# A change to a kernel

A Trainium2 kernel in raw Bass. Each change is traced through the code before it is run; then its result is given, and at the end why.

## The inputs

From the reference program:

~~~python
kernel_name = 'mk_prb_d1_jaxref_r4_3f738c'
~~~

The reference program's inputs, by name, type and shape:

~~~text
L0_attn_hidden_states: float32 [2, 1024, 1024]
L0_attn_q_weight: float32 [1024, 1024]
L0_attn_q_scale: float32 [1024]
L0_attn_k_weight: float32 [256, 1024]
L0_attn_k_scale: float32 [256]
L0_attn_v_weight: float32 [256, 1024]
L0_attn_v_scale: float32 [256]
L0_attn_o_weight: float32 [1024, 1024]
L0_attn_o_scale: float32 [1024]
L0_ffn_gate_w: int32 [1024, 3584]
L0_ffn_gate_z: int32 [8, 3584]
L0_ffn_gate_s: float32 [8, 3584]
L0_ffn_up_w: int32 [1024, 3584]
L0_ffn_up_z: int32 [8, 3584]
L0_ffn_up_s: float32 [8, 3584]
L0_ffn_down_w: int32 [3584, 1024]
L0_ffn_down_z: int32 [28, 1024]
L0_ffn_down_s: float32 [28, 1024]
~~~

## The kernel

This version passes the check below. Parts that the changes do not touch are left out, as marked.

~~~python
import concourse.bass as bass
from concourse import mybir
from contextlib import ExitStack
P = 128
T, H = 2048, 1024
S = 1024
KT = H // P
I = 3584
IT = I // P
PAIRS = IT // 2
D = 32
FQ, FK = 8, 2
NC = T // 512
# ... lines 14 to 19 left out
UNITS, STEPS = 32, 512
# ... lines 21 to 28 left out
def round_of(u, kt):
    return 8 * u + kt
# ... lines 31 to 40 left out
OUTPUTS = 2 * 2 * FQ
# ... lines 42 to 58 left out
def block_visit(k):
    hf, j = k // HALF_BLOCKS, k % HALF_BLOCKS
    if j < IT:
        return gu_visit(hf, j, KT - 1)
# ... lines 63 to 76 left out
def layer_kernel(nc, x, wq, sq, wk, sk, wv, sv, wo, so, gw, gz, gs, uw, uz, us, dw, dz, ds, out, zscr, wscr, yscr, kscr, vscr, rscr):
# ... lines 78 to 83 left out
    with ctx:
# ... lines 85 to 88 left out
        xT = sb("xT", [P, 2, 2, KT, S], f16)
# ... lines 90 to 96 left out
        def x_tile(i):
            c, j = i // 4, i % 4
            return x_all[:, c // 2, 4 * j:4 * j + 4, 256 * (c % 2):256 * (c % 2) + 256]
        def quarters(v):
            return v.rearrange("p (n c) -> p n c", n=4)
        wraw = view(zone_a, 32, 8192).rearrange("p (n c) -> p n c", n=8)
        wsg = view(zone_b, 24, 1024, f16).rearrange("p (n c) -> p n c", n=2)
        lst = view(zone_b, 28, 1024, f16).rearrange("p (n c) -> p n c", n=2)
        wT = view(zone_b, 32, 6144, f16).rearrange("p (k c) -> p k c", k=KT)
        hst = view(zone_b, 70, 1024, f16).rearrange("p (n c) -> p n c", n=2)
# ... lines 107 to 126 left out
        woT = view(zone_b, 20, 4096, f16).rearrange("p (k c) -> p k c", k=FQ)
        woraw = [view(zone_b, kb, 1024) for kb in (0, 12, 44, 48, 52, 12, 44, 8)]
        wosg = view(zone_b, 16, 1024, f16).rearrange("p (n c) -> p n c", n=2)
# ... lines 130 to 133 left out
        snat_g = snat[0:IT, :].rearrange("t (g c) -> t g c", g=KT)
        snat_u = snat[32:32 + IT, :].rearrange("t (g c) -> t g c", g=KT)
# ... lines 136 to 139 left out
        def x_half(hf):
            return xT[:, hf].rearrange("p h k t -> p (h k t)").bitcast(f32)
        znat = x_half(1)[0:IT, 0:3072].bitcast(i32)
        zf16 = x_half(1)[0:IT, 3072:4608].bitcast(f16)
# ... lines 144 to 150 left out
        id16 = sb("id16", [P, P], f16)
# ... lines 152 to 174 left out
        ps = ctx.enter_context(nc.psum_tensor("ps", [P, 8, 512], f32))
        def bank16(b):
            return ps[:, b, :].bitcast(f16)
        def turn_bank(i):
            return 2 if i in (1, 3) else 6
        def output_bank(n):
            return n % 4 if n < 12 else n % 6 if n < 36 else 3 + n % 3 if n < 46 else 6 + n % 2
        def output_before(n):
            same = [m for m in range(n) if output_bank(m) == output_bank(n)]
            return same[-1] if same else None
# ... lines 185 to 198 stand in the diff
        WSRC = [(wq, i * P) for i in range(FQ)] + [(wk, i * P) for i in range(FK)] + [(wv, i * P) for i in range(FK)]
        NW = len(WSRC)
        QKV = [10, 11] + list(range(10))
        def channels(c, p):
            return QKV[p] if c < NC - 1 else ([10, 11, 8, 9] + list(range(8)))[p]
# ... lines 204 to 216 left out
                engine.wait_ge(s["wT_out"], k + 1 if k < 7 else k // 2 + 4)
        def wait_low_parts(engine, n):
            engine.wait_ge(s["xlv_out"], min(n, 2) if n < 4 else 3)
            if n >= 3:
                engine.wait_ge(s["xl_out"], 1 if n < 5 else n - 3)
# ... lines 222 to 231 stand in the diff
                    sp.wait_ge(s["abs_done"], k - 7)
                src, w0 = WSRC[QKV[k]]
                sp.dma_start(wraw[:, k % 8, :], src[w0:w0 + P, :]).then_inc(s[f"w_in{k % 8}"], 16)
            load_x(0)
            for k in range(8):
                load_w(k)
            load_x(1)
            for k, (v, n, c0) in enumerate(((sq, FQ, 0), (sk, FK, 8), (sv, FK, 10), (so, FQ, 12))):
                sp.dma_start(spar[:, c0:c0 + n], v.rearrange("(t p) -> p t", p=P),
                             allow_slow_non_contiguous=True).then_inc(s["par_in"], 16)
            for k in range(8, NW):
                load_w(k)
            for m, zsrc in enumerate((gz, uz)):
                sp.dma_start(znat[:, m * 1024:(m + 1) * 1024].rearrange("t (g c) -> t g c", g=KT),
                             zsrc.rearrange("g (t c) -> t g c", c=P)).then_inc(s["znat_in"], 16)
# ... lines 247 to 256 stand in the diff
                    for h in range(4):
                        sp.dma_start(qst[buf][to:to + 32, h, :], qz[32 * h:32 * h + 32, g, part, c0:c0 + 512]
                                     ).then_inc(s[f"q_in{buf}"], 16)
            def load_k(g):
                for part, to in ((0, 0), (0, 32), (1, 64)):
                    sp.dma_start(kst[to:to + 32, g % 2, :], kscr[g // 4, part, 32 * (g % 4):32 * (g % 4) + 32, :]
                                 ).then_inc(s[f"k_in{g % 2}"], 16)
# ... lines 264 to 285 left out
                sp.wait_ge(s["rs_out"], 16 * (u + 1))
                for h in range(4):
                    sp.dma_start(den[32 * h:32 * h + 32, u % 2, :], rscr[u, 512 * h:512 * h + 512].partition_broadcast(32)
                                 ).then_inc(s[f"rb_in{u % 2}"], 16)
            sp.wait_ge(s["lq_ok"], 20)
# ... lines 291 to 303 stand in the diff
            sp.wait_ge(s["v_out"], 8)
            store_kv(1)
            def load_tables():
                sp.wait_ge(s["st_pe"], 32 * (UNITS - 2))
                sp.dma_start(snat_g, gs.rearrange("g (t c) -> t g c", c=P)).then_inc(s["snat_in"], 16)
                sp.dma_start(snat_u, us.rearrange("g (t c) -> t g c", c=P)).then_inc(s["snat_in"], 16)
                sp.dma_start(snat_d, ds).then_inc(s["snat_in"], 16)
            def load_wo(i):
                if i >= 4:
# ... lines 313 to 318 stand in the diff
                    sp.wait_ge(s[f"weights{n % 4}"], 16 * (n // 4))
                sp.dma_start(wscr[t, m, :, :], zscr[t, m, :].partition_broadcast(P)).then_inc(s[f"preset{n % 4}"], 16)
            sp.wait_ge(s["z_out"], 16)
            for e in range(STEPS):
                u, k = e // 16, e % 16
                if e % 9 == 0 and FIRST_WEIGHTS + e // 9 < TILES:
                    preset_weights(FIRST_WEIGHTS + e // 9)
                if u % 2 == 0 and k == 2 and u + 2 < UNITS:
                    if u:
                        sp.wait_ge(s["pv_pe"], round_of(u, 0))
# ... lines 329 to 343 left out
                if k == 14 and u + 3 < UNITS:
                    sp.wait_ge(s["st_pe"], 32 * u + 32)
                    load_q(u + 3)
                    if u % 2 == 1:
                        load_k(u // 2 + 2)
# ... lines 349 to 360 left out
            def store_y(n):
                ot, b, s2 = n % 16 // 2, n // 16, n % 2
                sp.wait_ge(s["acc_ok"], n + 1)
                sp.dma_start(yscr[ot, :, b * S + s2 * 512:b * S + s2 * 512 + 512], ro[:, n % 4, :]).then_inc(s[f"y_out{n % 4}"], 16)
# ... lines 365 to 371 left out
                sp.dma_start(rows(hf, n), rows_of(x, hf, n)).then_inc(s[f"xr_in{n % 2}"], 16)
            def store_rows(hf, n):
                sp.wait_ge(s["turn_ok"], 4 * (4 * hf + n) + 4)
                sp.dma_start(rows_of(out, hf, n), rows(hf, n)).then_inc(s["out_ok"], 16)
            def store_blocks(n):
# ... lines 377 to 382 stand in the diff
            sp.wait_ge(s["pv_pe"], round_of(UNITS - 1, 6) + 1)
            wait_sum(sp, UNITS - 1, 3, 0)
            load_wo(3)
            wait_sum(sp, UNITS - 1, 3, 1)
            load_wo(4)
# ... lines 388 to 394 stand in the diff
                    store_inverse(UNITS - 1)
                elif n == 4:
                    spread_inverse(UNITS - 1)
                elif n == 3:
                    sp.wait_ge(s["wosgn_ok"], 3)
                    sp.wait_ge(s["woabs_ok"], 3)
# ... lines 401 to 404 left out
                elif n == 12:
                    for j in range(4):
                        sp.wait_ge(s[f"weights{j}"], 16 * (TILES // 4))
                    sp.wait_ge(s["wosgn_ok"], 5)
                    sp.wait_ge(s["woabs_ok"], 5)
# ... lines 410 to 449 left out
        def _(pool):
            nc.gpsimd.memset(id32[:], 0.0).then_inc(s["ident"], 1)
            nc.gpsimd.memset(id16[:], 0.0).then_inc(s["ident"], 1)
            pool.wait_ge(s["ident"], 2)
            for m in (id32, id16):
# ... lines 455 to 458 left out
            def add_weights(n):
# ... lines 460 to 464 left out
                if m < 2:
                    src = (gw, uw)[m].rearrange("(g p) i -> p g i", p=P)[:, :, t * P:(t + 1) * P]
                    dst = wscr[t, m, :, :].rearrange("p (g c) -> p g c", g=KT)
# ... lines 468 to 470 left out
            def preset_first(n):
                t, m = n // 3, n % 3
                nc.gpsimd.dma_start(wscr[t, m, :, :], zscr[t, m, :].partition_broadcast(P)).then_inc(s[f"first{n % 4}"], 16)
            pool.wait_ge(s["z_out"], 16)
# ... lines 475 to 519 left out
            def split_hidden(hf, t):
                n = IT * hf + t
                pool.wait_ge(s["dve_ok"], gu_visit(hf, t, KT - 1) + 1)
# ... lines 523 to 525 left out
            def add_attention(hf, oh, s2):
                pool.wait_ge(s["act_ok"], dn_visit(hf, oh, IT - 1, s2) + 1)
                pool.wait_ge(s[f"y_in{2 * hf + oh}"], 16)
                to = sums(hf, oh)[:, 2 * s2, :]
                nc.gpsimd.tensor_tensor(to, to, sil[:, s2, :], add).then_inc(s["add_ok"], 1)
# ... lines 531 to 535 left out
                for oh in range(2):
                    for s2 in range(2):
                        add_attention(hf, oh, s2)
        @block.scalar
        def _(act):
# ... lines 541 to 548 stand in the diff
                act.wait_ge(s["xl_pe"], i + 1)
                A(xT[:, i // 8, 1, :, (i % 8) * P:(i % 8 + 1) * P], bank16(turn_bank(i) + 1).rearrange("p (k c) -> p k c", k=KT),
                  ACT.Copy).then_inc(s["xl_out"], 1)
            def signs(k):
                act.wait_ge(s[f"w_in{k % 8}"], 16 * (k // 8 + 1))
# ... lines 554 to 556 left out
            def evac_weights(k):
                f = QKV[k]
                assert not by_dve(k)
                act.wait_ge(s["wT_pe"], k + 1)
                A(wT[:, :, f * P:(f + 1) * P], bank16(4 + k % 2).rearrange("p (k c) -> p k c", k=KT),
                  ACT.Copy).then_inc(s["wT_out"], 1)
            def deviation(c):
                act.wait_ge(s["stat_ok"], c + 1)
# ... lines 565 to 572 stand in the diff
            A(cols(152, 1), id32[:, 0:1], ACT.Sqrt)
            signs(0)
            deviation(0)
            signs(1)
            evac_weights(0)
# ... lines 578 to 580 left out
            evac_high(0)
            high(2)
            evac_high(1)
            high(3)
            evac_high(2)
            evac_high(3)
            evac_low(2)
# ... lines 588 to 593 left out
            def evac_output(c, p):
# ... lines 595 to 603 left out
                A(output(p), ps[:, output_bank(n), :], ACT.Copy, scale=cc[:, channels(c, p):channels(c, p) + 1]).then_inc(s["y_ok"], 1)
            def mask_output(c, p):
                n = 12 * c + p
                if n >= 1:
                    act.wait_ge(s["r_ok"], n)
                act.wait_ge(s["y_ok"], n + 1)
                A(mask, output(p), ACT.Abs, scale=0.0).then_inc(s["mask_ok"], 1)
# ... lines 611 to 616 stand in the diff
                b, s2 = c // 2, c % 2
                for fv in range(2):
                    act.wait_ge(s["v_pe"], 2 * c + fv + 1)
                    src = ps[:, 6 + fv, :].rearrange("p (t g d) -> p g t d", t=4, g=4)
                    A(vz[:, b * 8 + fv * 4:b * 8 + fv * 4 + 4, 4 * s2:4 * s2 + 4, :], src, ACT.Copy,
                      scale=fac[:, 2:3]).then_inc(s["v_out"], 1)
            def exp_step(e):
                if e == 6:
                    act.wait_ge(s["kv_out"], 64)
                if e >= 8:
                    u, kt = (e - 8) // 16, (e - 8) % 16 // 2
                    act.wait_ge(s["pv_pe"], round_of(u, kt) + 1)
# ... lines 629 to 634 left out
            for c in range(NC):
                i = 4 * (c + 1)
                for p in range(12):
                    if (c, p) == (NC - 1, 11):
# ... lines 639 to 657 left out
                    if c + 1 < NC:
                        if p == 1:
                            deviation(c + 1)
                            if c + 2 == NC:
                                A(cols(152, 1), gam, ACT.Exp, scale=0.0)
                        elif p == 4:
                            high(i if c else i + 1)
# ... lines 665 to 684 stand in the diff
                act.wait_ge(s["pv_pe"], round_of(u, 7) + 1)
                if u >= 2:
                    act.wait_ge(s["ol_ok"], u - 1)
                A(num[:, u % 2, :], ps[:, 6, :], ACT.Copy).then_inc(s["ev_ok"], 1)
            def evacuate_sums(u):
# ... lines 690 to 692 left out
                A(den[:, u % 2, :], ps[:, 7, :], ACT.Copy).then_inc(s["evd_ok"], 1)
            def head_of(u):
                act.wait_ge(s["mu_ok"], u + 1)
                c0 = 512 * (u % 2)
                A(qz[:, u // 2, 0, c0:c0 + 512], num[:, u % 2, :], ACT.Copy).then_inc(s["oh_ok"], 1)
# ... lines 698 to 704 stand in the diff
                act.wait_ge(s["o_pe"], n + 1)
                if n >= 2:
                    act.wait_ge(s["acc_ok"], n - 1)
                act.wait_ge(s["co_ok"], wo_group(ot) + 1)
                A(yo2[:, n % 2, :], ps[:, attention_bank(n), :], ACT.Copy, scale=cc[:, ot + 12:ot + 13]).then_inc(s["yo_ok"], 1)
            exp_step(0)
            evac_output(NC - 1, 11)
            for e in range(STEPS):
# ... lines 713 to 715 left out
                if e == 0:
                    mask_output(NC - 1, 11)
                elif e in (5, 7):
                    head(NC - 1, 10 + (e - 5) // 2)
# ... lines 720 to 729 left out
            for n in range(OUTPUTS):
                if n % 2 == 1 and 2 <= (n + 3) // 2 < FQ:
# ... lines 732 to 740 left out
            def act_gate(hf, t, g):
# ... lines 742 to 744 left out
                if g < KT - 1:
# ... lines 746 to 765 left out
            for hf in range(HALVES):
                for j in range(PAIRS):
                    for g in range(KT):
# ... lines 769 to 775 left out
        def _(dve):
# ... lines 777 to 785 left out
            def moments(tiles):
                for i in tiles:
                    ch.inc(V.bn_stats(bn[:, i, 0:6], x_tile(i)[:, 0:2, :]))
                    ch.inc(V.bn_stats(bn[:, i, 6:12], x_tile(i)[:, 2:4, :]))
            def statistics(c):
# ... lines 791 to 794 left out
                b4 = slice(4 * c, 4 * c + 4)
                V.tensor_scalar(ve, mv[:, b4, 1], EPS, None, add).then_inc(s["stat_ok"], 1)
# ... lines 797 to 800 left out
            def inverse_deviation(c):
                dve.wait_ge(s["std_ok"], c + 1)
                if c > 0:
                    dve.wait_ge(s["norm_ok"], 4 * c)
# ... lines 805 to 814 left out
            def normalise(tiles):
                for i in tiles:
                    j = i % 4
                    V.tensor_scalar(x_tile(i), x_tile(i), mv[:, i, 0:1], rs[:, j:j + 1], sub, mult
                                    ).then_inc(s["norm_ok"], 1)
                for i in tiles:
                    dve.wait_ge(s["norm_ok"], i + 1)
# ... lines 822 to 828 stand in the diff
            for i in range(4):
                dve.wait_ge(s[f"x_first{i}"], 16)
                moments((i,))
            statistics(0)
            inverse_deviation(0)
            normalise((0, 1))
            normalise((2, 3))
            def place_low(i):
                dve.wait_ge(s["xl_pe"], i + 1)
                V.tensor_copy(xT[:, 0, 1, :, i * P:(i + 1) * P], bank16(turn_bank(i) + 1).rearrange("p (k c) -> p k c", k=KT)
                              ).then_inc(s["xlv_out"], 1)
            for i in range(3):
                low(i)
            place_low(0)
            low(3)
# ... lines 844 to 847 left out
            def place_weights(k):
                f = QKV[k]
                dve.wait_ge(s["wT_pe"], k + 1)
                V.tensor_copy(wT[:, :, f * P:(f + 1) * P], bank16(4 + k % 2).rearrange("p (k c) -> p k c", k=KT)
# ... lines 852 to 878 left out
            def negate_zeros():
                dve.wait_ge(s["znat_in"], 48)
                V.tensor_scalar(zf16, znat, -1.0, None, mult).then_inc(s["z_ok"], 1)
# ... lines 882 to 887 left out
            def clamp_output(c, p):
                n = 12 * c + p
                dve.wait_ge(s["y_ok"], n + 1)
# ... lines 891 to 897 left out
                V.copy_predicated(output(p), mask.bitcast(i32), clamped).then_inc(s["r_ok"], 1)
            def guard_output(c, p):
                clamp_output(c, p)
                keep_numbers(c, p)
# ... lines 902 to 907 stand in the diff
            def row_max(i):
                u = i // 16
                if i % 16 == 0 and u >= 2:
                    dve.wait_ge(s["top_ok"], u - 1)
# ... lines 912 to 927 left out
            for c in range(NC):
                i = 4 * (c + 1)
                for p in range(12):
                    if c + 1 < NC:
                        if p == 0:
                            dve.wait_ge(s[f"x_in{c + 1}"], 64)
# ... lines 934 to 939 left out
                        elif p == 2:
                            inverse_deviation(c + 1)
                            normalise((i, i + 1))
                        elif p == 3:
# ... lines 944 to 951 stand in the diff
                            top_max(0)
                    if (c, p) == (3, 9):
                        split_rows(0)
                    if (c, p) == (NC - 1, 11):
# ... lines 956 to 964 left out
                if c + 1 < NC:
# ... lines 966 to 979 left out
            def table_sizes():
                dve.wait_ge(s["snat_pe"], 1)
                dve.wait_ge(s["m_in1"], 32 * 11)
                ch.inc(V.tensor_scalar(tab.rearrange("p t m g -> p m g t"),
                                       ps[:, 0:2, 0:224].rearrange("p m (g t) -> p m g t", g=KT), 1.0 / XS, None, mult))
                ch.inc(V.tensor_copy(dtab.rearrange("p t o -> p o t"), ps[:, 2, 0:224].rearrange("p (o t) -> p o t", o=FQ)))
                settle()
                V.tensor_reduce(cmx, tab, AX, amax, apply_absolute_value=True).then_inc(s["cmx_ok"], 1)
                dve.wait_ge(s["cmx_ok"], 1)
            def common_maxima():
                dve.wait_ge(s["cmt_pe"], 1)
                ch.inc(V.tensor_reduce(cmt, ps[0:2 * IT, 0, 0:P], AX, amax))
                settle()
                V.tensor_scalar(diag, id32[0:2 * IT, 0:2 * IT], cmt, None, mult).then_inc(s["dg_ok"], 1)
            def common_product():
                dve.wait_ge(s["pmr_pe"], 1)
# ... lines 996 to 998 left out
                V.tensor_tensor(pmr, both[:, :, 0], pmr2, mult).then_inc(s["pmr_ok"], 1)
                dve.wait_ge(s["pmr_ok"], 1)
            flat = tab.rearrange("p t m g -> p (t m) g")
            floor, kept, few2 = flo[:, 0:56], own[:, 0:56], few.rearrange("p (a g) -> p a g", g=KT)
            dmx, dfl, dkept = cmx.rearrange("p t m -> p (t m)")[:, 0:FQ], flo[:, 56:64], own[:, 56:64]
            def quotients(part):
                if part == 0:
                    dve.wait_ge(s["wosgn_ok"], 6)
                    dve.wait_ge(s["woabs_ok"], 6)
# ... lines 1008 to 1011 left out
                    limited(flat, inv.rearrange("p t m g -> p (t m) g"), floor.unsqueeze(2).broadcast_to([P, 56, KT]), few2)
# ... lines 1013 to 1015 left out
                elif part == 2:
                    ch.inc(V.tensor_tensor(tab[:, :, :, 0:KT - 1], tab[:, :, :, 0:KT - 1], inv[:, :, :, 1:KT], mult))
                    ch.inc(V.tensor_tensor(tab[:, :, :, KT - 1], tab[:, :, :, KT - 1], kept.rearrange("p (t m) -> p t m", m=2), mult))
                    ch.inc(V.tensor_scalar(pmr, pmr, XS * XS, 1e-30, mult, amax))
                    settle()
                elif part == 3:
                    ch.inc(V.reciprocal(pmx, pmr))
                    settle()
                    ch.inc(V.scalar_tensor_tensor(tab[:, :, 1, KT - 1], pmx, 2.0 ** -12, tab[:, :, 1, KT - 1], mult, mult))
                    ch.inc(V.tensor_scalar(pmr, pmr, 2.0 ** 12, None, mult))
                    settle()
                    ch.inc(V.tensor_tensor(dtab, dtab, pmr.unsqueeze(2).broadcast_to([P, IT, FQ]), mult))
# ... lines 1028 to 1035 left out
                elif part == 5:
                    limited(dtab, dinv, dfl.unsqueeze(1).broadcast_to([P, IT, FQ]), few[:, 0:224].rearrange("p (t o) -> p t o", t=IT))
# ... lines 1038 to 1045 left out
            def output_magnitude(i):
                dve.wait_ge(s[f"wo_in{i % 4}"], 16 * (i // 4 + 1))
                V.tensor_reduce(ssum[:, 12 + i:13 + i], woraw[i], AX, add,
                                apply_absolute_value=True).then_inc(s["woabs_ok"], 1)
            def output_scales(group):
                a, b = WO_GROUPS[group]
# ... lines 1052 to 1060 stand in the diff
                u, k = e // 16, e % 16
                if e + LEAD < STEPS:
                    row_max(e + LEAD)
                if e == 0:
                    clamp_output(NC - 1, 11)
                elif e == 2:
                    keep_numbers(NC - 1, 11)
                elif e in (5, 7):
                    tail(NC - 1, 10 + (e - 5) // 2)
# ... lines 1070 to 1081 left out
                    ch.inc(V.tensor_scalar(fac[:, 2:3], cmr[:, 2:3], 256.0 * 1024.0 / QB, None, mult))
                    settle()
                if u == UNITS - 1:
                    if k == 2:
                        output_magnitude(0)
# ... lines 1087 to 1094 stand in the diff
                dve.wait_ge(s["yo_ok"], n + 1)
                if n >= 4:
                    dve.wait_ge(s[f"y_out{n % 4}"], 16 * (n // 4))
                if n >= 2:
                    dve.wait_ge(s["acc_ok"], n - 1)
                guard(yo2[:, n % 2, :], ro[:, n % 4, :], fino[:, n % 2, :]).then_inc(s["acc_ok"], 1)
            for j in (2, 3):
                for hp in range(2):
# ... lines 1103 to 1110 stand in the diff
                    output_magnitude(3)
                elif n == 2:
                    output_magnitude(4)
                    output_scales(1)
                    invert(UNITS - 1)
# ... lines 1116 to 1121 left out
            def dve_up(hf, t, g):
# ... lines 1123 to 1125 left out
                if g < KT - 1:
# ... lines 1127 to 1131 left out
            def dve_down(hf, oh, it, s2):
# ... lines 1133 to 1137 left out
                else:
                    dve.wait_ge(s[f"y_in{2 * hf + oh}"], 16)
                    to = sums(hf, oh)[:, 2 * s2 + 1, :].rearrange("p (a c) -> p a c", a=2)
                    V.scalar_tensor_tensor(to, pair, dtab[:, it, o:o + 1], to, mult, add).then_inc(s["dve_ok"], 1)
# ... lines 1142 to 1149 left out
            for hf in range(HALVES):
                for j in range(PAIRS):
# ... lines 1152 to 1154 left out
                    for g in range(KT):
# ... lines 1156 to 1164 left out
        def _(pe):
            MM = nc.tensor.matmul
            TR = nc.tensor.transpose
            pe.wait_ge(s["ident"], 4)
            def turn_weights(k):
# ... lines 1170 to 1172 left out
                for t in range(KT):
                    last = TR(bank16(4 + k % 2)[:, t * P:(t + 1) * P], wsg[:, k % 2, t * P:(t + 1) * P], id16[:])
                last.then_inc(s["wT_pe"], 1)
            def turn_high(i):
                pe.wait_ge(s["h_ok"], i + 1)
                if i >= 2:
                    pe.wait_ge(s["xh_out"], i - 1 if i < 4 else i)
                for t in range(KT):
                    last = TR(bank16(turn_bank(i))[:, t * P:(t + 1) * P], hst[:, i % 2, t * P:(t + 1) * P], id16[:])
                last.then_inc(s["xh_pe"], 1)
            def turn_low(i):
                pe.wait_ge(s["l_ok"], i + 1)
                if i >= 2:
                    wait_low_parts(pe, i - 1 if i < 4 else i)
                for t in range(KT):
                    last = TR(bank16(turn_bank(i) + 1)[:, t * P:(t + 1) * P], lst[:, i % 2, t * P:(t + 1) * P], id16[:])
                last.then_inc(s["xl_pe"], 1)
            def row_scores(i, half):
                u = i // 16
                if i % 16 == 0 and half == 0:
                    pe.wait_ge(s[f"q_in{u % 3}"], 192 * (u // 3 + 1))
                    if u % 2 == 0:
                        pe.wait_ge(s[f"k_in{u // 2 % 2}"], 48 * (u // 4 + 1))
# ... lines 1196 to 1201 stand in the diff
                    last = MM(ps[a:a + wide, c % 3, :], qst[u % 3][0:96, i % 16 // 4, c0:c0 + wide],
                              kst[0:96, u // 2 % 2, half * 512:(half + 1) * 512], start=True, stop=True)
                last.then_inc(s["s_pe"], 1)
            def maxima_rows(u):
                pe.wait_ge(s["top_ok"], u + 1)
                if u >= 2:
                    pe.wait_ge(s["evd_ok"], u - 1)
                MM(ps[0:16, 7, 0:P], mtop, id32[:], start=True, stop=True).then_inc(s["m_pe"], 1)
            def project(c, p):
# ... lines 1211 to 1219 stand in the diff
                    pe.wait_ge(s["mrow_ok"], 1)
                if output_before(n) is not None:
                    pe.wait_ge(s["y_ok"], output_before(n) + 1)
                for kt in range(KT):
                    for part in range(2):
                        last = MM(ps[:, output_bank(n), :], wT[:, kt, f * P:(f + 1) * P],
                                  xT[:, b2, part, kt, s2 * 512:(s2 + 1) * 512],
                                  start=(kt == 0 and part == 0), stop=(kt == KT - 1 and part == 1))
                    if kt == 3:
                        for r in early_row(c, p, 0):
                            row_scores(r, 0)
                            row_scores(r, 1)
                last.then_inc(s["qkv_pe"], 1)
# ... lines 1233 to 1242 stand in the diff
            def key_scores(m):
                e, a = m // 2, m % 2
                u, kt, hp = e // 16, e % 16 // 2, e % 2
                if m % 32 == 0:
                    pe.wait_ge(s[f"m_in{u % 3}"], 32 * (u // 3 + 1))
                if m >= 3:
                    pe.wait_ge(s["exp_ok"], m - 2)
                for b in range(4):
                    last = MM(ps[32 * b:32 * b + 32, 3 + m % 3, :], kst[0:98, u // 2 % 2, kt * P + 32 * b:kt * P + 32 * b + 32],
                              qst[u % 3][0:98, 2 * hp + a, :], start=True, stop=True)
                last.then_inc(s["st_pe"], 1)
            def values(u, kt):
                pe.wait_ge(s["exp_ok"], 2 * (16 * u + 2 * kt + 2))
                if kt == 0:
# ... lines 1257 to 1260 left out
                    else:
                        pe.wait_ge(s["y_ok"], 12 * NC - 1)
                for h in range(4):
                    last = MM(ps[32 * h:32 * h + 32, 6, :], vst[:, u // 2 % 2, kt, :],
                              prob[:, prob_slot(2 * kt + h // 2), h % 2 * 512:(h % 2 + 1) * 512], start=(kt == 0), stop=(kt == 7))
                last.then_inc(s["pv_pe"], 1)
            def pair_sums(u, j):
# ... lines 1268 to 1270 left out
                if j == 0:
# ... lines 1272 to 1274 left out
                    else:
                        pe.wait_ge(s["y_ok"], 12 * NC)
                for h in range(4):
                    last = MM(ps[32 * h:32 * h + 32, 7, :], ones, duo[(n + h // 2) % 3][:, h % 2 * 512:(h % 2 + 1) * 512],
                              start=(j == 0), stop=(j == 3))
                last.then_inc(s["dn_pe"], 1)
            def turn_tables():
                pe.wait_ge(s["snat_in"], 48)
                pe.wait_ge(s["max_ok"], 2 * STEPS)
                for m, (nat, p0) in enumerate(((snat_g, 0), (snat_u, 32))):
                    for g in range(KT):
                        TR(ps[:, m, g * IT:(g + 1) * IT], nat[:, g, :], id32[p0:p0 + IT, p0:p0 + IT])
                for o in range(FQ):
                    last = TR(ps[:, 2, o * IT:(o + 1) * IT], snat_d[:, o * P:(o + 1) * P], id32[64:64 + IT, 64:64 + IT])
                last.then_inc(s["snat_pe"], 1)
            def turn_maxima():
                pe.wait_ge(s["cmx_ok"], 1)
                TR(ps[0:2 * IT, 0, 0:P], cmx.rearrange("p t m -> p (t m)"), id32[:]).then_inc(s["cmt_pe"], 1)
            def spread_maxima():
                pe.wait_ge(s["dg_ok"], 1)
# ... lines 1295 to 1307 stand in the diff
            turn_high(1)
            turn_low(0)
            turn_high(2)
            turn_low(1)
            turn_high(3)
# ... lines 1313 to 1319 stand in the diff
                        for k in ((2, 3), (4, 5), (6, 7), (8,), (9,), (), (10,), (), (11,))[p]:
# ... lines 1321 to 1335 stand in the diff
                    if (c, p) == (3, 7):
                        pe.wait_ge(s["v_out"], 2 * NC)
                        maxima_rows(0)
            for i in range(EARLY, LEAD):
                for half in range(2):
                    row_scores(i, half)
            pe.wait_ge(s["y_ok"], 12 * NC - 2)
# ... lines 1343 to 1345 left out
            for e in range(STEPS):
# ... lines 1347 to 1362 left out
                elif k == 7 and u + 1 < UNITS:
                    maxima_rows(u + 1)
                if u == UNITS - 2 and k == 9:
                    turn_tables()
                if u == UNITS - 2 and k == 11:
# ... lines 1368 to 1380 stand in the diff
                    pe.wait_ge(s["yo_ok"], n - 1)
                for kt in range(KT):
                    if (n, kt) == (0, 4):
                        pair_sums(UNITS - 1, 2)
                    for part in range(2):
                        last = MM(ps[:, attention_bank(n), :], woT[:, ot, kt * P:(kt + 1) * P],
                                  qz[:, 8 * b + kt, part, s2 * 512:(s2 + 1) * 512],
                                  start=(kt == 0 and part == 0), stop=(kt == KT - 1 and part == 1))
                last.then_inc(s["o_pe"], 1)
            pe.wait_ge(s["ol_ok"], UNITS // 2)
            for n in range(OUTPUTS):
                if n == 16:
                    pe.wait_ge(s["ol_ok"], UNITS)
                    pe.wait_ge(s["ev_ok"], UNITS)
                    pe.wait_ge(s["evd_ok"], UNITS)
# ... lines 1396 to 1403 stand in the diff
                    pe.wait_ge(s[f"wr_in{buf}"], 16 * (gu_block(hf, t) // RING + 1))
                for m, freed, done in ((0, "act_ok", "first_pe"), (1, "dve_ok", "second_pe")):
                    if v >= 2:
                        pe.wait_ge(s[freed], v - 1)
                    elif (v, m) == (1, 1):
                        pe.wait_ge(s["yo_ok"], OUTPUTS)
                    for c in range(2):
                        for part in range(2):
                            last = MM(ps[:, 4 * s2 + 2 * m + c, :], ring[:, buf, m * H + g * P:m * H + (g + 1) * P],
                                      xT[:, hf, part, g, c * 512:(c + 1) * 512],
                                      start=(g == 0 and part == 0), stop=(part == 1), skip_group_check=(g > 0))
                    last.then_inc(s[done], 1)
            def pe_down(hf, oh, it, s2):
# ... lines 1417 to 1421 left out
                for m, freed, done in ((0, "act_ok", "first_pe"), (1, "dve_ok", "second_pe")):
                    pe.wait_ge(s[freed], v - 1)
                    o = 2 * s2 + m
                    for c in range(2):
                        for part in range(2):
                            last = MM(ps[:, 4 * s2 + 2 * m + c, :],
# ... lines 1428 to 1430 left out
                    last.then_inc(s[done], 1)
            def pe_turn(hf, n, s2, visits):
# ... lines 1433 to 1438 left out
                for b in range(4):
                    c0 = (4 * th + b) * P
                    for o in range(4):
                        last = TR(ps[:, 4 * s2 + b, o * P:(o + 1) * P], sums(hf, oh)[:, o, c0:c0 + P], id32[:])
                    last.then_inc(s["turn_pe"], 1)
            for hf in range(HALVES):
                for j in range(PAIRS):
# ... lines 1446 to 1449 left out
                    for g in range(KT):
# ... lines 1451 to 1485 left out
~~~

## The check

Each version is built for the chip and then run in the instruction-level simulator with its race detector on. The run must end, and the outputs must be finite and agree with the reference within bounds. A version can fail by a data race, a semaphore race, a deadlock, NaN or inf, wrong values, a read of memory that it has not written, or a refusal by the build. The simulator fills memory that was never written with NaN and refuses most reads of bytes that still belong to an earlier tile.

## Change 1, to the kernel above

~~~diff
--- before.py
+++ after.py
@@ -185,14 +185,14 @@
         def attention_bank(n):
             return n % 2 if n < 16 else 6 + n % 2
         names = """x_first0 x_first1 x_first2 x_first3 x_in1 x_in2 x_in3 w_in0 w_in1 w_in2 w_in3 w_in4 w_in5 w_in6 w_in7 par_in snat_in znat_in z_out ident sgn_done abs_done wT_pe wT_out wTv_out
-            stat_ok std_ok norm_ok xc_ok h_ok l_ok xh_pe xl_pe xh_out xl_out xlv_out snat_pe z_ok cmx_ok cmt_pe dg_ok pmr_pe pmr_ok
+            stat_ok std_ok norm_ok xc_ok h_ok l_ok xh_pe xl_pe xh_out xl_out xlv_out xh_in0 xh_in1 xl_in0 xl_in1 snat_pe z_ok cmx_ok cmt_pe dg_ok pmr_pe pmr_ok
             cm_ok cmr_ok fac_ok chain
             qkv_pe y_ok mask_ok r_ok h2_ok lq_ok v_pe v_out
             kv_out q_in0 q_in1 q_in2 m_in0 m_in1 m_in2 k_in0 k_in1 v_in0 v_in1 const_ok
             s_pe max_ok top_ok m_pe mrow_ok sumv_ok tab_ok st_pe exp_ok pv_pe dn_pe sum_ok ev_ok evd_ok
             dc_in0 dc_in1 rc_ok rs_out rb_in0 rb_in1 mu_ok oh_ok ol_ok
             first0 first1 first2 first3 preset0 preset1 preset2 preset3 weights0 weights1 weights2 weights3 wgu_in0 wgu_in1 wd_in evb_ok
-            wo_in0 wo_in1 wo_in2 wo_in3 wosgn_ok woabs_ok woT_pe woT_out co_ok o_pe yo_ok ro_ok acc_ok
+            wo_in0 wo_in1 wo_in2 wo_in3 wosgn_ok woabs_ok woT_in0 woT_in1 co_ok o_pe yo_ok ro_ok acc_ok
             y_out0 y_out1 y_out2 y_out3 wr_in0 wr_in1 wr_in2 wr_in3
             first_pe second_pe act_ok dve_ok hi_ok lo_ok add_ok y_in0 y_in1 y_in2 y_in3 xr_in0 xr_in1 turn_pe turn_ok out_ok""".split()
         s = {n: sem(n) for n in names}
@@ -222,10 +222,20 @@
         block = ctx.enter_context(nc.Block())
         @block.sync
         def _(sp):
+            def load_tile(i):
+                b, c, r0 = i // 8, i // 4, (i % 8) * P
+                sp.dma_start(x_tile(i), quarters(x[b, r0:r0 + P, :])).then_inc(s[f"x_in{c}" if c else f"x_first{i}"], 16)
             def load_x(c):
                 for i in range(4 * c, 4 * c + 4):
-                    b, r0 = i // 8, (i % 8) * P
-                    sp.dma_start(x_tile(i), quarters(x[b, r0:r0 + P, :])).then_inc(s[f"x_in{c}" if c else f"x_first{i}"], 16)
+                    load_tile(i)
+            def turn_tile(i):
+                to = slice((i % 8) * P, (i % 8 + 1) * P)
+                if i == 8:
+                    sp.wait_ge(s["z_out"], 16)
+                sp.wait_ge(s["h_ok"], i + 1)
+                sp.dma_start_transpose(xT[:, i // 8, 0, :, to], hst[:, i % 2, :]).then_inc(s[f"xh_in{i % 2}"], 16)
+                sp.wait_ge(s["l_ok"], i + 1)
+                sp.dma_start_transpose(xT[:, i // 8, 1, :, to], lst[:, i % 2, :]).then_inc(s[f"xl_in{i % 2}"], 16)
             def load_w(k):
                 if k >= 8:
                     sp.wait_ge(s["sgn_done"], k - 7)
@@ -247,10 +257,16 @@
             sp.dma_start(znat[:, 2048:3072], dz).then_inc(s["znat_in"], 16)
             sp.wait_ge(s["sgn_done"], NW)
             sp.wait_ge(s["abs_done"], NW)
-            load_x(2)
-            sp.wait_ge(s["z_ok"], 1)
-            sp.dma_start(zscr.rearrange("t m c -> t (m c)"), zf16).then_inc(s["z_out"], 16)
-            load_x(3)
+            for j in range(4):
+                turn_tile(4 + j)
+                load_tile(8 + j)
+                if j == 2:
+                    sp.wait_ge(s["z_ok"], 1)
+                    sp.dma_start(zscr.rearrange("t m c -> t (m c)"), zf16).then_inc(s["z_out"], 16)
+            for j in range(4):
+                load_tile(12 + j)
+            for j in range(4):
+                turn_tile(8 + j)
             def load_q(u):
                 g, c0, buf = u // 2, 512 * (u % 2), u % 3
                 for part, to in ((0, 0), (1, 32), (0, 64)):
@@ -291,13 +307,17 @@
             sp.wait_ge(s["h2_ok"], 20)
             sp.wait_ge(s["v_out"], 4)
             store_kv(0)
+            turn_tile(12)
             sp.wait_ge(s["kv_out"], 32)
             load_k(0)
+            load_q(0)
+            turn_tile(13)
             load_v(0)
-            load_q(0)
+            load_k(1)
+            turn_tile(14)
+            turn_tile(15)
             load_q(1)
             load_q(2)
-            load_k(1)
             load_m(0)
             sp.wait_ge(s["lq_ok"], 32)
             sp.wait_ge(s["h2_ok"], 32)
@@ -313,6 +333,9 @@
                     sp.wait_ge(s["wosgn_ok"], i - 3)
                     sp.wait_ge(s["woabs_ok"], i - 3)
                 sp.dma_start(woraw[i], wo[i * P:(i + 1) * P, :]).then_inc(s[f"wo_in{i % 4}"], 16)
+            def turn_wo(i):
+                sp.wait_ge(s["wosgn_ok"], i + 1)
+                sp.dma_start_transpose(woT[:, i, :].rearrange("p (t c) -> p t c", t=KT), wosg[:, i % 2, :]).then_inc(s[f"woT_in{i % 2}"], 16)
             def preset_weights(n):
                 t, m = n // 3, n % 3
                 if n >= 4:
@@ -377,6 +400,8 @@
                 for b in range(4):
                     sp.wait_ge(s["turn_ok"], 4 * (4 + n) + b + 1)
                     sp.dma_start(rows_of(out, 1, n)[:, b, :], rows(1, n)[:, b, :]).then_inc(s["out_ok"], 16)
+            sp.wait_ge(s["snat_pe"], 1)
+            turn_wo(0)
             sp.wait_ge(s["pv_pe"], round_of(UNITS - 1, 5) + 1)
             wait_sum(sp, UNITS - 1, 2, 1)
             load_wo(2)
@@ -388,7 +413,11 @@
             sp.wait_ge(s["wosgn_ok"], 2)
             sp.wait_ge(s["woabs_ok"], 2)
             load_wo(5)
+            turn_wo(1)
+            sp.wait_ge(s["pv_pe"], round_of(UNITS - 1, 7) + 1)
             for n in range(OUTPUTS):
+                if n % 2 == 1 and 2 <= (n + 3) // 2 < FQ:
+                    turn_wo((n + 3) // 2)
                 if n == 1:
                     compact_sums(UNITS - 1)
                 elif n == 2:
@@ -541,8 +570,6 @@
             A = nc.scalar.activation
             def evac_high(i):
                 act.wait_ge(s["xh_pe"], i + 1)
-                if i == 8:
-                    act.wait_ge(s["z_out"], 16)
                 A(xT[:, i // 8, 0, :, (i % 8) * P:(i % 8 + 1) * P], bank16(turn_bank(i)).rearrange("p (k c) -> p k c", k=KT),
                   ACT.Copy).then_inc(s["xh_out"], 1)
             def evac_low(i):
@@ -565,8 +592,11 @@
                 A(sd_, ve, ACT.Sqrt).then_inc(s["std_ok"], 1)
             def high(i):
                 act.wait_ge(s["xc_ok"], i + 1)
+                if i >= 6:
+                    act.wait_ge(s[f"xh_in{i % 2}"], 16 * ((i - 4) // 2))
+                elif i >= 2:
+                    act.wait_ge(s["xh_pe"], i - 1)
                 if i >= 2:
-                    act.wait_ge(s["xh_pe"], i - 1)
                     act.wait_ge(s["l_ok"], i - 1)
                 A(quarters(hst[:, i % 2, :]), x_tile(i), ACT.Copy, scale=fl[:, i:i + 1]).then_inc(s["h_ok"], 1)
             act.wait_ge(s["ident"], 4)
@@ -611,6 +641,8 @@
             def head(c, p):
                 f, b, s2 = channels(c, p), c // 2, c % 2
                 act.wait_ge(s["r_ok"], 12 * c + p + 1)
+                if (c, f) == (2, 9):
+                    act.wait_ge(s["xl_in0"], 32 * (NC - 1))
                 z, f0, k = (qz, b * 8 + f, 0) if f < 8 else (kz, b * 2 + (f - 8), 1)
                 A(z[:, f0, 0, s2 * 512:(s2 + 1) * 512], output(p), ACT.Copy, scale=fac[:, k:k + 1]).then_inc(s["h2_ok"], 1)
             def evac_turned_values(c):
@@ -665,20 +697,9 @@
                         elif p == 5 and c:
                             high(i + 1)
                         elif p == 6:
-                            evac_high(i)
                             high(i + 2)
                         elif p == 7:
-                            evac_low(i)
-                            evac_high(i + 1)
                             high(i + 3)
-                        elif p == 8:
-                            evac_low(i + 1)
-                            evac_high(i + 2)
-                        elif p == 9:
-                            evac_low(i + 2)
-                            evac_high(i + 3)
-                        elif p == 10:
-                            evac_low(i + 3)
                 if c + 1 < NC:
                     head(c, 11)
             def evacuate_values(u):
@@ -698,7 +719,7 @@
             def output_signs(i):
                 act.wait_ge(s[f"wo_in{i % 4}"], 16 * (i // 4 + 1))
                 if i >= 2:
-                    act.wait_ge(s["woT_pe"], i - 1)
+                    act.wait_ge(s[f"woT_in{i % 2}"], 16 * (i // 2))
                 A(wosg[:, i % 2, :], woraw[i], ACT.Sign).then_inc(s["wosgn_ok"], 1)
             def evac_attention(n):
                 ot = n % 16 // 2
@@ -822,7 +843,9 @@
                     V.tensor_scalar(x_tile(i), x_tile(i), 64.0, -64.0, amin, amax).then_inc(s["xc_ok"], 1)
             def low(i):
                 dve.wait_ge(s["h_ok"], i + 1)
-                if i >= 2:
+                if i >= 6:
+                    dve.wait_ge(s[f"xl_in{i % 2}"], 16 * ((i - 4) // 2))
+                elif i >= 2:
                     dve.wait_ge(s["xl_pe"], i - 1)
                 V.scalar_tensor_tensor(quarters(lst[:, i % 2, :]), x_tile(i), fl[:, i:i + 1], quarters(hst[:, i % 2, :]),
                                        mult, sub).then_inc(s["l_ok"], 1)
@@ -902,6 +925,8 @@
             def tail(c, p):
                 f, b, s2 = channels(c, p), c // 2, c % 2
                 dve.wait_ge(s["h2_ok"], 10 * c + p - 1)
+                if (c, f) == (2, 9):
+                    dve.wait_ge(s["xl_in1"], 32 * (NC - 1))
                 z, f0, k = (qz, b * 8 + f, 0) if f < 8 else (kz, b * 2 + (f - 8), 1)
                 V.scalar_tensor_tensor(z[:, f0, 1, s2 * 512:(s2 + 1) * 512], output(p), fac[:, k:k + 1],
                                        z[:, f0, 0, s2 * 512:(s2 + 1) * 512], mult, sub).then_inc(s["lq_ok"], 1)
@@ -944,8 +969,8 @@
                             normalise((i + 2, i + 3))
                         elif c == 0 and p == 4:
                             low(i)
-                        elif (7 if c == 0 else 6) <= p < 10:
-                            low(i + p - 6)
+                        elif (6 if c == 0 else 5) <= p < 9:
+                            low(i + p - 5)
                     for r in early_row(c, p, 0) + early_row(c, p, 1):
                         row_max(r)
                         if r == 15:
@@ -1052,9 +1077,6 @@
                 dve.wait_ge(s["woabs_ok"], b)
                 channel_scales(12 + a, 12 + b)
                 V.tensor_scalar(cc[:, 12 + a:12 + b], cc[:, 12 + a:12 + b], fac[:, 2:3], None, mult).then_inc(s["co_ok"], 1)
-            def evac_output_weights(i):
-                dve.wait_ge(s["woT_pe"], i + 1)
-                V.tensor_copy(woT[:, i, :], bank16(2 + i % 2)).then_inc(s["woT_out"], 1)
             for i in range(EARLY, LEAD):
                 row_max(i)
             for e in range(STEPS):
@@ -1087,8 +1109,6 @@
                     elif k == 8:
                         output_magnitude(1)
                         output_scales(0)
-                    elif k == 9:
-                        evac_output_weights(0)
                     if by_vector(u, 1) and k % 4 == 3:
                         add_pair(u, k // 4, 1)
             def guard_attention(n):
@@ -1103,8 +1123,6 @@
                     wait_sum(dve, UNITS - 1, j, hp)
             for n in range(OUTPUTS):
                 guard_attention(n)
-                if n % 2 == 0 and n // 2 + 1 < FQ:
-                    evac_output_weights(n // 2 + 1)
                 if n == 0:
                     output_magnitude(2)
                 elif n == 1:
@@ -1196,6 +1214,8 @@
                 c = 2 * i + half
                 if c >= 3:
                     pe.wait_ge(s["max_ok"], c - 2)
+                else:
+                    pe.wait_ge(s["y_ok"], max(n for n in range(36) if output_bank(n) == c) + 1)
                 wide = P if i < LEAD else 32
                 for a in range(0, P, wide):
                     c0 = i % 4 * P + a
@@ -1211,9 +1231,13 @@
                 n, b2, s2, f = 12 * c + p, c // 2, c % 2, channels(c, p)
                 if c == 0:
                     wait_weights(pe, p)
-                if p == 0:
-                    pe.wait_ge(s["xh_out"], 4 * (c + 1))
-                    wait_low_parts(pe, 4 * (c + 1))
+                if p == 0 and c == 0:
+                    pe.wait_ge(s["xh_out"], 4)
+                    wait_low_parts(pe, 4)
+                elif p == 0:
+                    for j in range(2):
+                        pe.wait_ge(s[f"xh_in{j}"], 32 * c)
+                        pe.wait_ge(s[f"xl_in{j}"], 32 * c)
                 if n == 46:
                     pe.wait_ge(s["v_out"], 2 * NC)
                 elif n == 47:
@@ -1233,10 +1257,12 @@
             def turn_values(c):
                 for fv in range(2):
                     pe.wait_ge(s["r_ok"], 12 * c + fv + 1)
-                    if fv == 0:
-                        pe.wait_ge(s["xh_out"], 4 * (c + 1))
+                    if c:
+                        pe.wait_ge(s["v_out"], 2 * (c - 1) + fv + 1)
+                    elif fv == 0:
+                        pe.wait_ge(s["xh_out"], 4)
                     else:
-                        wait_low_parts(pe, 4 * (c + 1))
+                        wait_low_parts(pe, 4)
                     for t in range(4):
                         last = TR(ps[:, 6 + fv, t * P:(t + 1) * P], rv2[:, fv, t * P:(t + 1) * P], id32[:])
                     last.then_inc(s["v_pe"], 1)
@@ -1295,13 +1321,6 @@
                 for h in range(4):
                     last = MM(ps[32 * h:32 * h + 32, 1, 0:2 * IT], ones[0:2 * IT, :], diag, start=True, stop=True)
                 last.then_inc(s["pmr_pe"], 1)
-            def turn_output_weights(i):
-                pe.wait_ge(s["wosgn_ok"], i + 1)
-                if i >= 2:
-                    pe.wait_ge(s["woT_out"], i - 1)
-                for t in range(KT):
-                    last = TR(bank16(2 + i % 2)[:, t * P:(t + 1) * P], wosg[:, i % 2, t * P:(t + 1) * P], id16[:])
-                last.then_inc(s["woT_pe"], 1)
             turn_weights(0)
             turn_weights(1)
             turn_high(0)
@@ -1313,7 +1332,6 @@
             turn_low(2)
             turn_low(3)
             for c in range(NC):
-                i = 4 * (c + 1)
                 for p in range(12):
                     project(c, p)
                     if c == 0 and p < 9:
@@ -1321,15 +1339,6 @@
                             turn_weights(k)
                     if p == (3 if c else 4):
                         turn_values(c)
-                    if c + 1 < NC:
-                        if p == 6:
-                            pe.wait_ge(s["v_out"], 2 * c + 2)
-                            turn_high(i)
-                        elif 7 <= p < 10:
-                            turn_low(i + p - 7)
-                            turn_high(i + p - 6)
-                        elif p == 10:
-                            turn_low(i + 3)
                     for r in early_row(c, p, 1):
                         row_scores(r, 0)
                         row_scores(r, 1)
@@ -1368,13 +1377,11 @@
                     turn_maxima()
                 if u == UNITS - 2 and k == 14:
                     spread_maxima()
-                if u == UNITS - 1 and k == 9:
-                    turn_output_weights(0)
             values(UNITS - 1, 7)
             def attend_output(n):
                 ot, b, s2 = n % 16 // 2, n // 16, n % 2
                 if b == 0:
-                    pe.wait_ge(s["woT_out"], ot + 1)
+                    pe.wait_ge(s[f"woT_in{ot % 2}"], 16 * (ot // 2 + 1))
                 if n == 1:
                     pe.wait_ge(s["pmr_ok"], 1)
                 if 2 <= n < 16 or n >= 18:
@@ -1396,8 +1403,6 @@
                 attend_output(n)
                 if n == 1:
                     pair_sums(UNITS - 1, 3)
-                if n % 2 == 0 and n // 2 + 1 < FQ:
-                    turn_output_weights(n // 2 + 1)
             def pe_gate_up(hf, t, g):
                 v, s2, buf = gu_visit(hf, t, g), t % 2, gu_block(hf, t) % RING
                 if g == 0:
~~~

### Trace

1. Hunks in order.
- Names: adds xh_in0/1, xl_in0/1, woT_in0/1; drops woT_pe and woT_out.
- SP: load_tile and turn_tile, which issues DMA transposes hst/lst -> xT.
- SP order: turns 4..7 are mixed with loads 8..11 and the zscr store; then loads 12..15 and turns 8..11.
- SP before scores: turns 12..15 are threaded among load_k/q/v, with load_k(1) earlier and load_v(0) later.
- turn_wo: DMA transpose wosg -> woT, called for 0, 1, then 2..7 inside the OUTPUTS loop.
- ACT: z_out wait removed, high waits on xh_in, head (2,9) waits on xl_in0, evac calls for tiles 4..15 removed, output_signs waits on woT_in.
- DVE: low waits on xl_in and runs one p earlier, tail (2,9) waits on xl_in1, woT evacuations removed.
- PE: row_scores gets a y_ok wait, project and turn_values get new waits, turns of tiles 4..15 and of wo removed.

2. Are the new transposes legal? Source `hst[:, i % 2, :]` is [128, 1024] f16; destination `xT[:, i // 8, 0, :, to]` is [128, 8, 128] f16 in SBUF. The Trainium skill's DMA page asks for HWDGE, a 2-byte dtype, partitions in multiples of 16, an SBUF destination and 32-byte alignment. SP issues it; `to` starts at multiples of 256 bytes. The woT view is [128, 8, 128] f16 as well. The layout matches the old TR form: block t, channel on the partition, row as the column. All new transposes come from SP, so there is only one transposing stream, and the corruption the same page describes between two streams does not arise.

3. Do hst and lst get overwritten while a transpose reads them? Tile 4: high(4) waits xh_pe >= 3, so PE tile 2 is done. Tile 6: xh_in0 >= 16*((6-4)//2) = 16, so turn 4 landed. Tile 7: xh_in1 >= 16, turn 5. Tile 10: 48, turns 4, 6, 8. Tile 15: 16*5 = 80 on xh_in1, turns 5, 7, 9, 11, 13. low uses the same counts on xl_in; l_ok >= i-1 still keeps hst for low(i-2). Closed.

4. Can two DMAs on one of these semaphores be in flight together? Turn 6 waits `h_ok` 7, set by high(6), which waited xh_in0 16. So turn 4 finished first; the l_ok chain does the same for xl_in. Every wait sees one possible set of increments.

5. Does project read complete xT? c=1 waits 32 on each of the four semaphores: two tiles per parity, 4/6 and 5/7. c=2 waits 64; c=3 waits 96, six tiles per parity. The counts agree. c=0 keeps xh_out 4 and wait_low_parts(4), still fed by the four early tiles.

6. Does half 1 of xT overwrite znat or zf16 too soon? turn_tile(8) waits z_out 16, whose DMA follows z_ok. SP runs in order, so turns 9..15 come after that. Closed; this replaces the removed ACT wait.

7. Deadlock in the first chunk? SP needs sgn_done 12 and abs_done 12 before turn 4, while ACT at c=0, p=6 blocks in high(6) for xh_in0 16 and DVE at p=7 blocks in low(6). signs(11) needs wT_pe for tile 9, which PE issues at p=4, so it can precede p=6. The lines calling signs and magnitudes in the loop are left out, so this cannot be closed fully from print. Likewise z_ok now precedes load 11, so negate_zeros must precede the x_in2 wait at c=1, p=0; its call is left out. Nothing printed forms a cycle.

8. Later chunks: DVE calls low(i+p-5) at p = 5..8, so c=2 gives low(12..15). ACT runs high(12) at p=4, 13 at 5, 14 at 6, 15 at 7. Turn 12 sits behind lq_ok 20, h2_ok 20 and v_out 4, all products of c=0 and c=1, so high(14), wanting xh_in0 80, is served. At c=0, low(4) runs at p=4 and low(5..7) at p=6..8. No missing or repeated tile.

9. What reuses lst? lst is 4 KiB at zone_b 28, 2 KiB per slot. head(2, f=9) comes at p=11, writes part 0 of kz[3] and waits xl_in0 96; tail writes part 1 and waits xl_in1 96. That fits part 0 over slot 0 and part 1 over slot 1; kz's base is not printed. Do those waits cycle? Turn 15 needs high(15) at p=7 and low(15) at p=8, both before p=11. They do not.

10. Do the moved loads hit hst or lst? The passing kernel issued load_k, load_q and load_v after c=1's counts with no wait on the c=2 turns, so under its clean race check those targets cannot share bytes with hst or lst, then still in use. The new order adds only later issue.

11. PSUM: tiles 4..15 no longer use banks 6 and 7. turn_values(1), fv=0 waits v_out 1; c=3, fv=1 waits 2*2+1+1 = 6: the previous evacuation of that bank. At c=0 xh_out 4 and the low parts free banks 6 and 7. row_scores c=0,1,2 reuse banks 0,1,2: the maximum n below 36 is 30, 31, 32, so y_ok 31..33, evacuated before the score writes. Closed.

12. woT: turn_wo(i) waits wosgn_ok i+1. output_signs(2) waits woT_in0 16, signs(4) 32, signs(7) 48 on woT_in1. attend_output n=4, ot=2 waits woT_in0 32; n=14, ot=7 waits woT_in1 64. Counts agree, and the signs wait again leaves one transpose per semaphore.

13. Does the earlier woT write hit live bytes? woT rows are 2 KiB from zone_b 20. Row 0 waits snat_pe, row 1 (22..24) follows wait_sum(3,1), rows 2..7 (24..36) follow the last pv_pe. The SP order puts the sums of unit 31 first too. The views of prob and snat are left out, but the waits likely cover what lies at the row addresses.

14. Does SP stall in the OUTPUTS loop? At n=1 turn_wo(2) needs ACT's signs(2), placed at n=1 and fed by load_wo(2), issued earlier. At n=3 turn_wo(3) needs signs(3) with load_wo(3) issued; spread_inverse at n=4 follows. At n=11 turn_wo(7) needs signs(7); PE wants row 7 only at n=14. No cycle appears.

15. Weighing: counts, slots and banks close. The riskiest new access is the lst transpose beside the kz write at (2,9), closed by the xl_in0/xl_in1 waits of 96. What remains is the unseen placement of signs(11), its magnitude and negate_zeros, where a hang would be the first fault. The forecast is a pass.

Verdict before the run: it passes the check (chance of passing: 73 in 100).

### Result

The version passed the check. It also gave the right result on a Trainium2 chip.

## Why change 1 passed

A near version failed with a data race:

~~~text
PsumBankConflict: PSUM bank conflict (core 0): PE WRITE(ps) and the earlier Activation READ(ps) both use PSUM bank 0, partitions 0-31, and nothing orders them: the earlier instruction is Activation instruction #136 and engine PE is only synchronized with Activation instructions through #131.
Prior Instruction I-3324 : ACT Activation wait:S[lq_ok]>=22 out=[dt.float32@zone_set+30720:[[35584, 128], [1, 512]]] in=[dt.float32@ps_set:[[4096, 128], [1, 512]], 0, dt.float32@sm_set+44:[[274, 128], [1, 1]], 0] func=ActivationFunctionType.Copy  update:S[y_ok]++1
[cut]
~~~

From that version to this one:

~~~diff
--- before.py
+++ after.py
@@ -642,4 +642,6 @@
                 f, b, s2 = channels(c, p), c // 2, c % 2
                 act.wait_ge(s["r_ok"], 12 * c + p + 1)
+                if (c, f) == (2, 9):
+                    act.wait_ge(s["xl_in0"], 32 * (NC - 1))
                 z, f0, k = (qz, b * 8 + f, 0) if f < 8 else (kz, b * 2 + (f - 8), 1)
                 A(z[:, f0, 0, s2 * 512:(s2 + 1) * 512], output(p), ACT.Copy, scale=fac[:, k:k + 1]).then_inc(s["h2_ok"], 1)
@@ -924,4 +926,6 @@
                 f, b, s2 = channels(c, p), c // 2, c % 2
                 dve.wait_ge(s["h2_ok"], 10 * c + p - 1)
+                if (c, f) == (2, 9):
+                    dve.wait_ge(s["xl_in1"], 32 * (NC - 1))
                 z, f0, k = (qz, b * 8 + f, 0) if f < 8 else (kz, b * 2 + (f - 8), 1)
                 V.scalar_tensor_tensor(z[:, f0, 1, s2 * 512:(s2 + 1) * 512], output(p), fac[:, k:k + 1],
@@ -1211,4 +1215,6 @@
                 if c >= 3:
                     pe.wait_ge(s["max_ok"], c - 2)
+                else:
+                    pe.wait_ge(s["y_ok"], max(n for n in range(36) if output_bank(n) == c) + 1)
                 wide = P if i < LEAD else 32
                 for a in range(0, P, wide):
~~~

The most fragile place is the first score write to banks 0, 1 and 2. `output_bank` puts outputs 30, 31 and 32 there last among n < 36, and Activation reads them out with `y_ok`. For c < 3 `row_scores` has no `max_ok` wait, so the added line `pe.wait_ge(s["y_ok"], max(n for n in range(36) if output_bank(n) == c) + 1)` supplies the order: `y_ok` 31, 32 and 33.

The near version lacks that `else` branch. Its message names a PE write and an earlier Activation read in bank 0, the read incrementing `y_ok`, with PE synchronized only through Activation #131 and the read at #136. The read is likely output 30. Projections 34 and 35 ask only for `y_ok` 29 and 30, which is too early.

In the kernel before the change the order likely came indirectly: late in chunk 2 `turn_high` and `turn_low` waited on `xh_out` and `xl_out`, increments from Activation copies queued after those evacuations. The change removes those turns and copies. `early_row` and part of the Activation loop are left out, so this pairing is not fully printed.

The deciding rule, one bank and 32-partition quadrant touched by two engines needs an order, comes from the message and from the Trainium skill's PSUM page.

The trace in hindsight. The forecast was right. Step 11 decided it: "the maximum n below 36 is 30, 31, 32, so y_ok 31..33" recounts correctly and names the line whose absence broke the near version. It did not name the ordering that the removed turns had supplied.



Step 7 (`signs(11)`, its magnitude, `negate_zeros`), step 9 (base of `kz`), step 13 (views of `prob` and `snat`) and step 14 ("ACT's signs(2), placed at n=1") rested on left-out lines. The result settles the hang doubts of steps 7 and 14 for this build, and its race check found nothing in the overlaps of steps 9 and 13.

To carry over. When a change replaces PE transposes and their PSUM evacuations with DMA transposes, list the later PE writes to other banks that were ordered only through the removed waits, and check that each is still ordered after the last reader of its bank.
